# A change to a kernel

A Trainium2 kernel in raw Bass. Each change is traced through the code before it is run; then its result is given, and at the end why.

## The inputs

From the reference program:

~~~python
kernel_name = 'mk_adaln_attn_ffn_d1_seqx_r8_4a5e8a'
~~~

The reference program's inputs, by name, type and shape:

~~~text
x: float32 [32, 32, 256]
cond_2048: float32 [32, 256]
L0_cond_W_ih: float32 [256, 768]
L0_cond_W_hh: float32 [256, 768]
L0_cond_b_ih: float32 [768]
L0_cond_b_hh: float32 [768]
L0_attn_W_delta: float32 [256, 128]
L0_attn_W_dt: float32 [128, 256]
L0_attn_b_dt: float32 [256]
L0_attn_W_B: float32 [256, 16]
L0_attn_W_C: float32 [256, 16]
L0_attn_A_log: float32 [256, 16]
L0_attn_D: float32 [256]
L0_cond2_W_emb: float32 [256, 512]
L0_cond2_b_emb: float32 [512]
L0_cond2_g_norm: float32 [256]
L0_cond2_W_qkv: float32 [256, 768]
L0_cond2_g_q: float32 [16]
L0_cond2_g_k: float32 [16]
L0_cond2_W_out: float32 [256, 256]
L0_ffn_w1: float32 [1024, 256]
L0_ffn_b1: float32 [1024]
L0_ffn_ln_g: float32 [1024]
L0_ffn_ln_b: float32 [1024]
L0_ffn_w2: float32 [256, 1024]
L0_ffn_b2: float32 [256]
~~~

## The kernel

This version passes the check below. Parts that the changes do not touch are left out, as marked.

~~~python
from contextlib import ExitStack
import concourse.bass as bass
from concourse import mybir
F32 = mybir.dt.float32
BF16 = mybir.dt.bfloat16
ALU = mybir.AluOpType
ACT = mybir.ActivationFunctionType
AX = mybir.AxisListType
P = 128
B = 32
T = 32
D = 256
Q = D // P
N = 16
R = 128
TC = 4
NBLK = T // TC
STEP = Q * B
BLK = TC * STEP
W = STEP * N
PAD = TC
HEADS = 16
DH = D // HEADS
F = 1024
FK = F // P
TILES = B * T // P
MAGIC = 1.5 * 2.0 ** 23
EPS_Q, EPS_F = 1e-6, 1e-5
LEAST = 1e-5
def count(i, per, more):
    return i * per + more
def build(nc, t_in, out):
    with ExitStack() as ctx:
        def sb(name, shape, dt=F32):
            return ctx.enter_context(nc.sbuf_tensor(name, shape, dt))
        def pb(name, shape, dt=F32):
            return ctx.enter_context(nc.psum_tensor(name, shape, dt))
        def sem(name):
            return ctx.enter_context(nc.semaphore(name))
# ... lines 40 to 76 left out
        hg = sb("hg", [P, 2, TC, STEP])
# ... lines 78 to 89 left out
        delta_g = sb("delta_g", [P, 2, TC, STEP])
        u_g = sb("u_g", [P, 2, TC, STEP])
        decay = sb("decay", [P, 2, Q, N, 32])
        fed = sb("fed", [P, TC, Q, N, 32])
        kept = sb("kept", [P, Q, N, 32])
        state = sb("state", [P, 2, Q, N, 32])
        read = sb("read", [P, 2, TC, Q, N, 32])
        yT = sb("yT", [P, TC, Q, B])
        x2T = sb("x2T", [P, Q, B, PAD + T])
        banks = pb("banks", [P, 8, 512])
        gates = [banks[:, 0], banks[:, 1]]
# ... lines 101 to 104 left out
        unused_abs = kept[:].rearrange("p q n c -> p (q n c)")
        x2 = decay[:].rearrange("p k q n c -> p (k q n c)").rearrange("p (q c) -> p q c", q=Q)
        r1 = gi[:].rearrange("p t c -> p (t c)")
        sq = r1[:, 0:2048].rearrange("p (q c) -> p q c", q=Q)
# ... lines 109 to 126 left out
        xiT = w_hh[:].rearrange("p q j c -> p (q j c)")[:, 0:T * B].bitcast(BF16).rearrange("p (q c) -> p q c", q=Q)
        r4 = state[:].rearrange("p k q n c -> p (k q n c)")
        x_rnd = r4.rearrange("p (i c) -> p i c", i=TILES)
        x_int = w_ih[:].rearrange("p q c -> p (q c)")[:, 0:T * B].bitcast(BF16).rearrange("p (i c) -> p i c", i=TILES)
# ... lines 131 to 166 left out
        hg_ready = sem("hg_ready")
        dg_ready = sem("dg_ready")
        ug_ready = sem("ug_ready")
        dh_ready = sem("dh_ready")
        da_ready = sem("da_ready")
        decay_ready = sem("decay_ready")
        fed_ready = sem("fed_ready")
        kept_ready = sem("kept_ready")
        state_ready = sem("state_ready")
        read_ready = sem("read_ready")
        y_done = sem("y_done")
        yT_ready = sem("yT_ready")
        x2_ready = sem("x2_ready")
        stored = sem("stored")
        pad_ready = sem("pad_ready")
# ... lines 182 to 249 left out
        yt_psum = sem("yt_psum")
        yt_ready = sem("yt_ready")
        rt_psum = sem("rt_psum")
        res_ready = sem("res_ready")
        o_psum = sem("o_psum")
        out_ready = sem("out_ready")
        block = ctx.enter_context(nc.Block())
        LOADS_X = [(w_ih, "w_ih"), (cols, "cols")]
        LOADS = [(h_init, "h_init"), (ident, "ident"), (b_hn, "b_hn"), (w_hh, "w_hh"),
                 (w_delta, "w_delta"), (w_bc, "w_bc"), (w_dt, "w_dt"), (a_log, "a_log"), (eye, "eye")]
        LOADS_B = [(w_emb, "w_emb"), (mean_ones, "mean_ones"), (w_out, "w_out"),
                   (w_qkv, "w_qkv"), (head_ones, "head_ones")]
        PROJ = [(g, c0, cn) for c0, cn in ((0, 2 * TC * B), (256, 384), (640, 384)) for g in range(6)]
        AHEAD = 6
        PROJ_BANKS = ys + spare
        def projections(i, s):
            return range(AHEAD + 2 * s, AHEAD + 2 * s + 2) if i == 0 else range(AHEAD + 8 + s, AHEAD + 9 + s)
        DVE_TILES = ((0, 1), (4, 5))
        POOL_TILES = ((2, 3), (6, 7))
        def wait_normed(engine, i):
            half, n = i // 4, i % 2
            engine.wait_ge(yd_ready if i in DVE_TILES[half] else yp_ready, 2 * half + n + 1)
        @block.sync
        def _(sp):
            sp.dma_start(xT[:, :, 0:256], t_in["xT"][:, :, 0:256]).then_inc(loaded_x, 16)
            for tile, name in LOADS_X:
                sp.dma_start(tile[:], t_in[name]).then_inc(loaded_x, 16)
            for tile, name in LOADS:
                sp.dma_start(tile[:], t_in[name]).then_inc(loaded, 16)
            sp.dma_start(xT[:, :, 256:], t_in["xT"][:, :, 256:]).then_inc(loaded_xr, 16)
            sp.dma_start(w_raw, t_in["w12"]).then_inc(loaded_w, 16)
            for tile, name in LOADS_B:
                sp.dma_start(tile[:], t_in[name]).then_inc(loaded_b, 16)
            for tile, name in ((b1_all, "b1"), (ln_g_all, "ln_g"), (ln_b_all, "ln_b"), (b2_all, "b2")):
                sp.dma_start(tile[:], t_in[name].broadcast_to(list(tile.shape))).then_inc(loaded_b, 16)
            for i in range(TILES):
                sp.wait_ge(out_ready, i + 1)
                sp.dma_start(out[i * P:(i + 1) * P, :], outs[:, i, :]).then_inc(stored, 16)
            sp.wait_ge(stored, 16 * TILES)
        B_IH, B_HH, B_DT, D_SKIP, B_EMB, G_NORM, G_Q, G_K, EVEN = 0, 6, 12, 14, 16, 20, 22, 23, 24
        ALL_B = 16 * (len(LOADS_B) + 4)
        @block.tensor
        def _(pe):
            def project(k):
                g, c0, cn = PROJ[k]
                bank = PROJ_BANKS[k % 4]
                if k == AHEAD:
                    pe.wait_ge(loaded_xr, 16)
                if k >= 4:
                    pe.wait_ge(gi_sb, k - 3)
                for q in range(Q):
                    mm = pe.matmul(bank[:, 0:cn], w_ih[:, q, g * P:(g + 1) * P], xT[:, q, c0:c0 + cn],
                                   start=(q == 0), stop=(q == Q - 1))
                mm.then_inc(gi_psum, 1)
# ... lines 304 to 308 left out
            def gru(i, par, s):
                bank = gates[s % 2]
                if isinstance(i, int) and i == 0 and s == 0:
                    pe.wait_ge(gi_g, AHEAD)
                pe.matmul(bank[:, 0:3 * STEP], ident[:],
                          gi[:, bass.ds(i * TC + s, 1), 0:3 * STEP].rearrange("p o c -> p (o c)"),
                          start=True, stop=False)
                pe.wait_ge(h_ready, count(i, TC, s + 1))
                prev = hs[:, 1 - par, TC - 1] if s == 0 else hs[:, par, s - 1]
                for q in range(Q):
                    for j in range(4):
                        mm = pe.matmul(bank[32 * j:32 * j + 32, 0:3 * STEP], prev[:, q, :], w_hh[:, q, j, :],
                                       start=False, stop=(q == Q - 1))
                mm.then_inc(gates_ready, 1)
            def low_rank(i, par):
                bank = prep[1 - par]
                for q in range(Q):
                    pe.matmul(bank[:, 0:TC * 2 * N], w_bc[:, q, :], hs[:, 1 - par, :, q, :],
                              start=(q == 0), stop=(q == Q - 1))
                for q in range(Q):
                    mm = pe.matmul(bank[:, 384:512], w_delta[:, q, :], hs[:, 1 - par, :, q, :],
                                   start=(q == 0), stop=(q == Q - 1))
                mm.then_inc(low_psum, 1)
            def step_size(i, par):
                bank = prep[1 - par]
                pe.wait_ge(low_ready, count(i, 1, 0))
                pe.wait_ge(bc_ready, count(i, 1, 0))
                for q in range(Q):
                    mm = pe.matmul(bank[:, 128:384].rearrange("p (t q b) -> p t q b", t=TC, q=Q)[:, :, q, :],
                                   w_dt[:, q * P:(q + 1) * P], low[:], start=True, stop=True)
                mm.then_inc(v_psum, 1)
            def sum_states(i, par, s):
                bank = ys[1 - par]
                if s == 0:
                    pe.wait_ge(read_ready, count(i, 1, -1))
                    pe.wait_ge(read_pool, count(i, 3, -3))
                for n in range(s * N // TC, (s + 1) * N // TC):
                    mm = pe.matmul(bank[:, 0:BLK], ident[:],
                                   read[:, 1 - par, :, :, n, :].rearrange("p t q c -> p (t q) c"),
                                   start=(n == 0), stop=(n == N - 1))
                if s == TC - 1:
                    mm.then_inc(y_done, 1)
            def decay_rates(i, par, s):
                if s == 0:
                    pe.wait_ge(steps_ready, count(i, 4, -4))
                for q in range(Q):
                    pe.wait_ge(decay_ready, count(i, Q * TC, Q * s + q + 1 - 2 * Q * TC))
                    pe.matmul(spare[q][:], steps[:, par, s, q, :], rates[:, q].rearrange("p n c -> p (n c)"),
                              start=True, stop=True).then_inc(da_ready, 1)
            def modulation():
                pe.wait_ge(loaded_b, ALL_B)
                for c in range(2 * Q):
                    for q in range(Q):
                        pe.matmul(prep[1][:, c * B:(c + 1) * B], w_emb[:, q, c * P:(c + 1) * P], h_init[:, q, :],
                                  start=(q == 0), stop=(q == Q - 1))
                pe.wait_ge(wsum_ready, 4)
                for half in range(2):
                    mm = pe.matmul(prep[1][:, 4 * B:4 * B + 2], mean_ones[:], w_sum[:, half], start=(half == 0),
                                   stop=(half == 1))
                mm.then_inc(emb_psum, 1)
            def body(i, par, do_gru, do_prep, do_big, do_y):
                for s in range(TC):
                    if do_gru:
                        gru(i, par, s)
                    if isinstance(i, int) and i < 2:
                        for k in projections(i, s):
                            project(k)
                        if i == 1 and s == 0:
                            modulation()
                    if do_big and s == 0:
                        decay_rates(i, par, 0)
                    if do_y and s == 0:
                        sum_states(i, par, 0)
                    if s == 0 and do_prep:
                        if not do_gru:
                            pe.wait_ge(h_ready, T + 1)
                        low_rank(i, par)
                    if do_big and s + 1 < TC:
                        decay_rates(i, par, s + 1)
                    if s == 1 and do_prep:
                        step_size(i, par)
                    if do_y and s > 0:
                        sum_states(i, par, s)
            body(0, 0, True, False, False, False)
            body(1, 1, True, True, False, False)
            pe.wait_ge(gi_g, len(PROJ))
            pe.wait_ge(rates_ready, Q)
            with pe.Fori(1, NBLK // 2) as m:
                for par in range(2):
                    body(m * 2 + par, par, True, True, True, True)
            body(NBLK, 0, False, True, True, True)
            body(NBLK + 1, 1, False, False, True, True)
            body(NBLK + 2, 0, False, False, False, True)
            for n in range(2):
                for q in range(Q):
# ... lines 404 to 413 left out
            for c in range(2):
# ... lines 415 to 424 left out
                for half in range(Q):
                    pe.wait_ge(qksq_ready, 2 * c + half + 1)
                    for n in range(2):
                        mm = pe.matmul(banks[:, 4 + 2 * half + n], head_ones[:], sq[:, half, n * 512:(n + 1) * 512],
                                       start=True, stop=True)
                    mm.then_inc(qkss_psum, 1)
            pe.wait_ge(qkln_ready, 4)
# ... lines 432 to 438 left out
            def logits(i):
# ... lines 440 to 445 left out
                for half in range(Q):
                    for g in range(4):
                        for r in range(4):
                            c = i * P + 32 * r
                            mm = pe.matmul(banks[32 * r:32 * r + 32, 4 * (i % 2) + g, 64 * half:64 * half + 64],
                                           qT[32 * g:32 * g + 32, half, c:c + 32],
                                           k_split[32 * g:32 * g + 32, half, :, c:c + 32], start=True, stop=True)
                mm.then_inc(s_psum, 1)
            def values(i):
# ... lines 455 to 460 left out
                for half in range(Q):
                    for r in range(4):
                        for g in range(4):
                            f = half * P + 32 * g
                            mm = pe.matmul(banks[32 * g:32 * g + 32, 4 * (i % 2) + r, 64 * half:64 * half + 64],
                                           v_tok[32 * r:32 * r + 32, i, f:f + 32],
                                           p_of[32 * r:32 * r + 32, g, half, :], start=True, stop=True)
                mm.then_inc(pv_psum, 1)
            def project_out(i):
                pe.wait_ge(oT_ready, i + 1)
                for q in range(Q):
                    mm = pe.matmul(banks[:, 4 * (i % 2), 256:512], oT[:, i % 2, q, :], w_out[:, q, :],
                                   start=(q == 0), stop=(q == Q - 1))
                mm.then_inc(z_psum, 1)
# ... lines 475 to 481 left out
            def turn_x(i):
                if i % 4 == 0:
                    pe.wait_ge(xr2, i // 4 + 1)
                if i >= 2:
                    pe.wait_ge(xt_ready, i - 1)
                at = banks[:, 2 + i % 2, 0:P].bitcast(BF16)
                for q in range(Q):
                    mm = pe.transpose(at[:, q * P:(q + 1) * P], x_int[:, i, q * P:(q + 1) * P], ident_b[:])
                mm.then_inc(xt_psum, 1)
# ... lines 491 to 502 left out
            def turn_h(i):
                pe.wait_ge(yq2, i + 1)
                if i >= 2:
                    pe.wait_ge(yt_ready, i - 1)
                at = banks[:, i % 2].bitcast(BF16)
                for j in range(FK):
                    mm = pe.transpose(at[:, j * P:(j + 1) * P], y_int[:, i % 4, j * P:(j + 1) * P], ident_b[:])
                mm.then_inc(yt_psum, 1)
            def second_layer(i):
                pe.wait_ge(yt_ready, i + 1)
                if i >= 2:
                    pe.wait_ge(out_ready, i - 1)
                for j in range(FK):
                    mm = pe.matmul(banks[:, 2 + i % 2, 0:D], yiT[:, i % 4, j, :], w2i[:, j, :],
                                   start=(j == 0), stop=(j == FK - 1))
                mm.then_inc(o_psum, 1)
# ... lines 519 to 524 left out
        def _(act):
            def project(k):
                g, c0, cn = PROJ[k]
                act.wait_ge(gi_psum, k + 1)
                if k >= 4:
                    act.wait_ge(gi_g, k - 3)
                act.activation(giT[:, k % 4, 0:cn], PROJ_BANKS[k % 4][:, 0:cn], ACT.Identity,
                               bias=b_rzn[:, g:g + 1]).then_inc(gi_sb, 1)
# ... lines 533 to 538 left out
            def weight_sum(k):
                w, half = k // 2, k % 2
                if k == 0:
                    act.wait_ge(loaded_w, 16)
                else:
                    act.wait_ge(wsum_ready, k)
                act.activation(unused_abs, w_raw[:, w, half * 1024:(half + 1) * 1024], ACT.Abs,
                               accum_out=w_sum[:, half, w:w + 1]).then_inc(wsum_ready, 1)
            def gru_rz(i, s):
                act.wait_ge(gates_ready, count(i, TC, s + 1))
                act.activation(rz[:], gates[s % 2][:, 0:4 * B], ACT.Tanh, scale=0.5).then_inc(rz_ready, 1)
            def gru_n(i, s):
                act.wait_ge(npre_ready, count(i, TC, s + 1))
                act.activation(n_gate[:], n_pre[:], ACT.Tanh).then_inc(n_ready, 1)
            def exp_decay(i, s):
                for q in range(Q):
                    act.wait_ge(da_ready, count(i, Q * TC, Q * s + q + 1 - 2 * Q * TC))
                    if q == 0:
                        act.wait_ge(kept_ready, count(i, TC, s + 1 - 2 * TC))
                    act.activation(decay[:, s % 2, q].rearrange("p n c -> p (n c)"), spare[q][:], ACT.Exp,
                                   scale=-1.0).then_inc(decay_ready, 1)
            def copy_low(i, par):
                act.wait_ge(low_psum, count(i, 1, 0))
                act.activation(low[:], prep[1 - par][:, 384:512], ACT.Copy).then_inc(low_ready, 1)
                for q in range(Q):
                    to = x2T[:, q, :, bass.ds(i * TC + (PAD - TC), TC)].rearrange("p b t -> p t b")
                    act.activation(to, hs[:, 1 - par, :, q, :], ACT.Copy,
                                   scale=cols[:, D_SKIP + q:D_SKIP + q + 1]).then_inc(dh_ready, 1)
            def soft_exp(i, par):
                act.wait_ge(v_psum, count(i, 1, 0))
                for q in range(Q):
                    act.activation(sp_e[:, :, q, :],
                                   prep[1 - par][:, 128:384].rearrange("p (t q b) -> p t q b", t=TC, q=Q)[:, :, q, :],
                                   ACT.Exp, bias=cols[:, B_DT + q:B_DT + q + 1]).then_inc(spe_ready, 1)
            def soft_log(i, par):
                act.wait_ge(spm_ready, count(i, 1, 0))
                act.activation(sp_l[:], sp_e[:], ACT.Ln, bias=1.0).then_inc(spl_ready, 1)
            def spread_steps(i, par):
                act.wait_ge(delta_ready, count(i, 2, 0))
                if isinstance(i, int) and i == 1:
                    act.wait_ge(zeroed, 2)
                for j in range(4):
                    act.activation(steps[32 * j:32 * j + 32, 1 - par, :, :, 32 * j:32 * j + 32].rearrange("p t q b -> p (t q) b"),
                                   deltaT[32 * j:32 * j + 32].rearrange("p t q b -> p (t q) b"), ACT.Copy).then_inc(steps_ready, 1)
            def body(i, par, do_gru, do_prep, do_big):
                for s in range(TC):
                    if do_gru:
                        gru_rz(i, s)
                        gru_n(i, s)
                    if isinstance(i, int) and i < 2:
                        for k in projections(i, s):
                            project(k)
                    if isinstance(i, int) and i == 0 and s >= 2:
                        weight_sum(2 * s - 4)
                        weight_sum(2 * s - 3)
                    if do_big and s == 0:
                        exp_decay(i, 0)
                    if do_prep and s == 0:
                        copy_low(i, par)
                    if do_big and s + 1 < TC:
                        exp_decay(i, s + 1)
                    if do_prep and s == 1:
                        soft_exp(i, par)
                    if do_prep and s == 2:
                        soft_log(i, par)
                    if do_prep and s == 3:
                        spread_steps(i, par)
            body(0, 0, True, False, False)
            body(1, 1, True, True, False)
            with act.Fori(1, NBLK // 2) as m:
                for par in range(2):
                    body(m * 2 + par, par, True, True, True)
            body(NBLK, 0, False, True, True)
            body(NBLK + 1, 1, False, False, True)
            for q in range(Q):
                act.wait_ge(x2c_ready, q + 1)
# ... lines 615 to 639 left out
            def even_heads(i):
                act.wait_ge(pv_psum, i + 1)
                o_of = banks[:, 4 * (i % 2):4 * (i % 2) + 4, 0:128].rearrange("p r (h e c) -> p h e r c", h=Q, e=2)
                if i >= 2:
                    act.wait_ge(z_psum, i - 1)
                for half in range(Q):
                    act.activation(oT[:, i % 2, half].rearrange("p (r c) -> p r c", r=4), o_of[:, half, 0], ACT.Copy,
                                   scale=cols[:, EVEN:EVEN + 1]).then_inc(oe_ready, 1)
            def take_z(i):
                act.wait_ge(z_psum, i + 1)
                act.activation(z_tok[:, i], banks[:, 4 * (i % 2), 256:512], ACT.Copy).then_inc(zc_ready, 1)
                act.wait_ge(zc_ready, i + 1)
                if i >= 1:
                    act.wait_ge(zsq_ready, i)
                act.activation(x_rnd[:, 0], z_tok[:, i], ACT.Square, accum_out=st[:, 0, i:i + 1]).then_inc(zsq_ready, 1)
# ... lines 655 to 663 left out
            HALF = TILES // 2
# ... lines 665 to 671 left out
            def square(pair):
                for i in (2 * pair, 2 * pair + 1):
                    wait_normed(act, i)
                    if i >= 1:
                        act.wait_ge(ysq_ready, i)
                    act.activation(unused, h_act[:, i], ACT.Square, accum_out=st2[:, 3, i:i + 1]).then_inc(ysq_ready, 1)
            def scale_round(pair):
                act.wait_ge(ysc_ready, pair + 1)
                act.wait_ge(ymx_ready, 2 * pair + 2)
                for i in (2 * pair, 2 * pair + 1):
                    act.activation(h_act[:, i], h_act[:, i], ACT.Identity, scale=st2[:, 7, i:i + 1],
                                   bias=MAGIC).then_inc(yr_ready, 1)
            def copy_turned(pair):
                for i in (2 * pair, 2 * pair + 1):
                    act.wait_ge(yt_psum, i + 1)
                    act.activation(yiT[:, i % 4].rearrange("p j c -> p (j c)"), banks[:, i % 2].bitcast(BF16), ACT.Copy).then_inc(yt_ready, 1)
# ... lines 688 to 692 left out
        def _(dve):
            dve.wait_ge(loaded_x, 48)
            dve.tensor_tensor(b_rzn[:, 0:4], cols[:, B_IH:B_IH + 4], cols[:, B_HH:B_HH + 4], ALU.add).then_inc(bias_ready, 1)
            dve.tensor_copy(b_rzn[:, 4:6], cols[:, B_IH + 4:B_IH + 6]).then_inc(bias_ready, 1)
            def project(k):
                g, c0, cn = PROJ[k]
                dve.wait_ge(gi_sb, k + 1)
                at = (g if g < 4 else g + 2) * B
                dve.transpose(gi[:, c0 // B:(c0 + cn) // B, at:at + B],
                              giT[:, k % 4, 0:cn].rearrange("p (t b) -> p t b", b=B)).then_inc(gi_g, 1)
            dve.wait_ge(loaded, 16 * len(LOADS))
            dve.tensor_copy(hs[:, 1, TC - 1], h_init[:]).then_inc(h_ready, 1)
            dve.transpose(hg[:, 1, TC - 1, :], h_init[:].rearrange("p q b -> p (q b)")).then_inc(hg_ready, 1)
            dve.tensor_copy(gi[:, :, 2 * STEP:3 * STEP], b_hn[:].unsqueeze(1).broadcast_to([P, T, STEP])).then_inc(const_ready, 1)
            for k in range(AHEAD):
                project(k)
            def gru_mid(i, par, s):
                prev = hg[:, 1 - par, TC - 1] if s == 0 else hg[:, par, s - 1]
                dve.wait_ge(rz_ready, count(i, TC, s + 1))
                dve.scalar_tensor_tensor(r_hn[:], rz[:, 0:STEP], 1.0, gates[s % 2][:, 2 * STEP:3 * STEP], ALU.add,
                                         ALU.mult).then_inc(rhn_ready, 1)
                dve.tensor_scalar(z_rest[:], rz[:, STEP:2 * STEP], -0.5, 0.5, ALU.mult, ALU.add).then_inc(z_ready, 1)
                dve.wait_ge(hg_ready, count(i, TC, s + 1))
                dve.scalar_tensor_tensor(z_h2[:], rz[:, STEP:2 * STEP], 1.0, prev, ALU.add, ALU.mult).then_inc(z_ready, 1)
                dve.wait_ge(rhn_ready, count(i, TC, s + 1))
                dve.scalar_tensor_tensor(n_pre[:], r_hn[:], 0.5,
                                         gi[:, bass.ds(i * TC + s, 1), 3 * STEP:].rearrange("p o c -> p (o c)"),
                                         ALU.mult, ALU.add).then_inc(npre_ready, 1)
            def gru_end(i, par, s):
                dve.wait_ge(n_ready, count(i, TC, s + 1))
                dve.wait_ge(z_ready, count(i, 2 * TC, 2 * s + 2))
                dve.tensor_tensor(z_n[:], z_rest[:], n_gate[:], ALU.mult).then_inc(zn_ready, 1)
                if s == 0 and not (isinstance(i, int) and i < 2):
                    dve.wait_ge(v_psum, count(i, 1, -1))
                    dve.wait_ge(ug_ready, count(i, 1, -1))
                    dve.wait_ge(dh_ready, count(i, 2, -2))
                dve.wait_ge(zn_ready, count(i, TC, s + 1))
                dve.scalar_tensor_tensor(hg[:, par, s], z_h2[:], 0.5, z_n[:],
                                         ALU.mult, ALU.add).then_inc(hg_ready, 1)
                dve.wait_ge(hg_ready, count(i, TC, s + 2))
                dve.transpose(hs[:, par, s].rearrange("p q b -> p (q b)"), hg[:, par, s]).then_inc(h_ready, 1)
            def over_n(tile, s):
                return tile[:, s, :].rearrange("p (q c) -> p q c", q=Q).unsqueeze(2).broadcast_to([P, Q, N, 32])
            def states_of(par, s, which):
                at = 2 * N * s + N * which
                return bc[:, par, at:at + N].unsqueeze(1).broadcast_to([P, Q, N]).unsqueeze(3).broadcast_to([P, Q, N, 32])
            def feed(i, par, s):
                if s == 0:
                    dve.wait_ge(ug_ready, count(i, 1, -1))
                    dve.wait_ge(bc_ready, count(i, 1, -1))
                dve.wait_ge(state_ready, count(i, TC, s + 1 - 2 * TC))
                dve.tensor_tensor(fed[:, s], over_n(u_g[:, par], s), states_of(par, s, 0), ALU.mult).then_inc(fed_ready, 1)
            def keep(i, par, s):
                dve.wait_ge(decay_ready, count(i, Q * TC, Q * s + 2 * Q - 2 * Q * TC))
                dve.wait_ge(state_ready, count(i, TC, s - TC))
                dve.tensor_tensor(kept[:], decay[:, s % 2], state[:, (s + 1) % 2], ALU.mult).then_inc(kept_ready, 1)
            def read_out(i, par, s):
                dve.wait_ge(state_ready, count(i, TC, s + 1 - TC))
                dve.tensor_tensor(read[:, par, s], state[:, s % 2], states_of(par, s, 1), ALU.mult).then_inc(read_ready, 1)
            def turn_y(i, par):
                dve.wait_ge(y_done, count(i, 1, -1))
                if isinstance(i, int):
                    dve.wait_ge(x2_ready, i - 2)
                dve.transpose(yT[:].rearrange("p t q b -> p (t q b)"), ys[1 - par][:, 0:BLK]).then_inc(yT_ready, 1)
            def make_rates():
                dve.wait_ge(a_ready_s, 1)
                for q in range(Q):
                    dve.tensor_tensor(rates[:, q], a_pos[:, q].unsqueeze(2).broadcast_to([P, N, 32]),
                                      eye[:].unsqueeze(1).broadcast_to([P, N, 32]), ALU.mult).then_inc(rates_ready, 1)
            def set_up():
                dve.wait_ge(emb_psum, 1)
                for c in range(2 * Q):
                    dve.tensor_scalar(mod[:, c], prep[1][:, c * B:(c + 1) * B], cols[:, B_EMB + c:B_EMB + c + 1], None,
                                      ALU.add).then_inc(emb_taken, 1)
                dve.tensor_scalar(w_scale[:], prep[1][:, 4 * B:4 * B + 2], 1.0 / F, LEAST, ALU.mult, ALU.max).then_inc(emb_taken, 1)
                dve.wait_ge(emb_taken, 5)
                for q in range(Q):
                    dve.tensor_scalar(mod[:, q], mod[:, q], 1.0, cols[:, G_NORM + q:G_NORM + q + 1], ALU.add,
                                      ALU.mult).then_inc(mod_ready, 1)
                dve.reciprocal(w_inv[:], w_scale[:]).then_inc(winv_ready, 1)
# ... lines 773 to 776 left out
                for q in range(Q):
                    dve.tensor_tensor(w_out[:, q, q * P:(q + 1) * P], w_out[:, q, q * P:(q + 1) * P], ident[:], ALU.add).then_inc(small_ready, 1)
            def quantise_weight(step):
                for w, to in enumerate((w1i[:].rearrange("p q c -> p (q c)"), w2i[:].rearrange("p q c -> p (q c)"))):
                    if step == 0:
                        dve.wait_ge(winv_ready, 1)
                        op = dve.tensor_scalar(w_raw[:, w], w_raw[:, w], w_inv[:, w:w + 1], MAGIC, ALU.mult, ALU.add)
                    elif step == 1:
                        dve.wait_ge(wq_done, w + 1)
                        op = dve.tensor_scalar(w_raw[:, w], w_raw[:, w], -MAGIC, -1.0, ALU.add, ALU.max)
                    else:
                        dve.wait_ge(wq_done, w + 3)
                        op = dve.tensor_scalar(to, w_raw[:, w], 1.0, None, ALU.min)
                    op.then_inc(wq_done, 1)
            def body(i, par, do_gru, do_prep, do_big, do_y):
                if do_big:
                    feed(i, par, 0)
                for s in range(TC):
                    if do_gru:
                        gru_mid(i, par, s)
                    if do_prep and s == 2:
                        dve.wait_ge(spe_ready, count(i, 2, 0))
                        dve.tensor_scalar(sp_e[:], sp_e[:], 1e18, None, ALU.min).then_inc(spm_ready, 1)
                    if do_big and s + 1 < TC:
                        feed(i, par, s + 1)
                    if do_prep and s == 3:
                        dve.wait_ge(spl_ready, count(i, 1, 0))
                        for q in range(Q):
                            dve.scalar_tensor_tensor(
                                deltaT[:, :, q, :],
                                prep[1 - par][:, 128:384].rearrange("p (t q b) -> p t q b", t=TC, q=Q)[:, :, q, :],
                                cols[:, B_DT + q:B_DT + q + 1], sp_l[:, :, q, :], ALU.add, ALU.max).then_inc(delta_ready, 1)
                    if do_gru:
                        gru_end(i, par, s)
                    if do_prep and s == 3:
                        dve.wait_ge(delta_ready, count(i, 2, 0))
                        dve.transpose(delta_g[:, 1 - par].rearrange("p t c -> p (t c)"),
                                      deltaT[:].rearrange("p t q b -> p (t q b)")).then_inc(dg_ready, 1)
                    if isinstance(i, int) and i < 2:
                        for k in projections(i, s):
                            project(k)
                    if isinstance(i, int) and i == 0 and s == 3:
                        make_rates()
                    if isinstance(i, int) and i == 1:
                        if s == 0:
                            set_up()
                        else:
                            quantise_weight(s - 1)
                    if do_big:
                        keep(i, par, s)
                    if do_prep and s == 0:
                        dve.wait_ge(low_ready, count(i, 1, 0))
                        if not (isinstance(i, int) and i < 2):
                            dve.wait_ge(read_pool, count(i, 3, -3))
                        dve.transpose(bc[:, 1 - par], prep[1 - par][:, 0:TC * 2 * N]).then_inc(bc_ready, 1)
                    if do_big and s == 1:
                        read_out(i, par, 0)
                if do_y:
                    turn_y(i, par)
            body(0, 0, True, False, False, False)
            body(1, 1, True, True, False, False)
            dve.wait_ge(wq_done, 6)
            with dve.Fori(1, NBLK // 2) as m:
                for par in range(2):
                    body(m * 2 + par, par, True, True, True, True)
            body(NBLK, 0, False, True, True, True)
            body(NBLK + 1, 1, False, False, True, True)
            body(NBLK + 2, 0, False, False, False, True)
            dve.wait_ge(x2_ready, NBLK + 1)
            for q in range(Q):
                dve.tensor_tensor(x2[:, q].rearrange("p (b t) -> p b t", b=B), x2T[:, q, :, PAD:],
                                  xT[:, q].rearrange("p (t b) -> p b t", b=B), ALU.add).then_inc(x2c_ready, 1)
            dve.wait_ge(rt_psum, TILES)
            for h in range(2):
                dve.tensor_tensor(res[:, 4 * h:4 * h + 4], banks[:, 4 + 2 * h:6 + 2 * h].rearrange("p k (i c) -> p (k i) c", c=D),
                                  b2_all[:].unsqueeze(1).broadcast_to([P, 4, D]), ALU.add).then_inc(res_ready, 1)
            for q in range(Q):
                dve.wait_ge(xm_ready, q + 1)
                dve.wait_ge(rstd_ready, 1)
                dve.tensor_tensor(xn[:, q], xn[:, q], rstd, ALU.mult).then_inc(xr_ready, 1)
            for q in range(Q):
                dve.wait_ge(xr_ready, q + 1)
                shift = mod[:, Q + q].unsqueeze(2).broadcast_to([P, B, T])
                dve.tensor_tensor(xn[:, q].rearrange("p (b t) -> p b t", b=B), xn[:, q].rearrange("p (b t) -> p b t", b=B),
                                  shift, ALU.add).then_inc(xn_ready, 1)
            dve.wait_ge(small_ready, 6)
            for c in range(2):
# ... lines 864 to 873 left out
            def less_max(i):
                s_of = banks[:, 4 * (i % 2):4 * (i % 2) + 4, 0:128].rearrange("p g (h c) -> p g h c", c=32)
                dve.wait_ge(s_psum, i + 1)
                dve.tensor_reduce(mx[:, i].rearrange("p (g h) -> p g h", g=4), s_of, AX.X, ALU.max).then_inc(mx_ready, 1)
                dve.wait_ge(mx_ready, i + 1)
                dve.tensor_tensor(e_all[:, i].rearrange("p (g h c) -> p g h c", g=4, c=32), s_of,
                                  mx[:, i].rearrange("p (g h) -> p g h", g=4).unsqueeze(3).broadcast_to([P, 4, 4, 32]),
                                  ALU.subtract).then_inc(sub_ready, 1)
            def invert_sums(i):
                dve.wait_ge(exp_ready, i + 1)
                dve.tensor_reduce(den[:, i], e_all[:, i].rearrange("p (h c) -> p h c", c=32), AX.X, ALU.add).then_inc(den_ready, 1)
                dve.wait_ge(den_ready, i + 1)
                dve.reciprocal(den[:, i], den[:, i]).then_inc(inv_ready, 1)
            def turn_probs(i):
                dve.wait_ge(p_ready, i + 1)
                if i >= 4:
                    dve.wait_ge(pv_psum, i - 3)
                dve.transpose(pT[:, i % 4], e_all[:, i]).then_inc(pT_ready, 1)
            def odd_heads(i):
                dve.wait_ge(oe_ready, 2 * i + 2)
                o_of = banks[:, 4 * (i % 2):4 * (i % 2) + 4, 0:128].rearrange("p r (h e c) -> p h e r c", h=Q, e=2)
                for half in range(Q):
                    to = oT[:, i % 2, half].rearrange("p (r c) -> p r c", r=4)
                    last = dve.scalar_tensor_tensor(to, o_of[:, half, 1], cols[:, EVEN + 1:EVEN + 2], to, ALU.mult, ALU.add)
                last.then_inc(oT_ready, 1)
            def largest_z(i):
                dve.wait_ge(zc_ready, i + 1)
                dve.tensor_reduce(st[:, 1, i:i + 1], z_tok[:, i], AX.X, ALU.max, apply_absolute_value=True).then_inc(zmx_ready, 1)
            AFTER = 2
            for i in range(TILES):
# ... lines 904 to 918 left out
            dve.wait_ge(zmx_ready, TILES)
            dve.tensor_scalar(st[:, 2], st[:, 0], 1.0 / D, EPS_F, ALU.mult, ALU.add).then_inc(c0, 1)
            dve.wait_ge(c0p, 1)
            dve.tensor_tensor(st[:, 4], st[:, 1], st[:, 3], ALU.mult).then_inc(c0, 1)
# ... lines 923 to 930 left out
            for i in range(TILES):
                dve.tensor_scalar(x_rnd[:, i], z_tok[:, i], st[:, 7, i:i + 1], MAGIC, ALU.mult, ALU.add).then_inc(xr1, 1)
                if i % 4 == 3:
                    dve.wait_ge(xr1, i + 1)
                    dve.tensor_scalar(x_int[:, i - 3:i + 1], x_rnd[:, i - 3:i + 1], -MAGIC, None, ALU.add).then_inc(xr2, 1)
            for i in range(TILES):
                dve.wait_ge(h_psum, i + 1)
                k = 4 + 2 * (i % 2)
                dve.scalar_tensor_tensor(h_act[:, i], banks[:, k:k + 2].rearrange("p k c -> p (k c)"), st[:, 6, i:i + 1],
                                         b1_all[:], ALU.mult, ALU.add).then_inc(hb_ready, 1)
            def two(k, pair):
                return st2[:, k, 2 * pair:2 * pair + 2]
            def moments(half):
# ... lines 944 to 952 left out
                dve.tensor_scalar(st2[:, 0, tiles[0]:tiles[-1] + 1], mv[:, tiles[0]:tiles[-1] + 1, 1], EPS_F, None,
                                  ALU.add).then_inc(var_ready, 1)
            def normalise_for_pool(half):
                dve.wait_ge(rv_ready, half + 1)
                for i in POOL_TILES[half]:
                    dve.tensor_scalar(h_act[:, i], h_act[:, i], mv[:, i, 0:1], st2[:, 1, i:i + 1], ALU.subtract,
                                      ALU.mult).then_inc(xh_ready, 1)
            def normalise(half):
                for k, i in enumerate(DVE_TILES[half]):
                    dve.scalar_tensor_tensor(h_act[:, i], h_act[:, i], mv[:, i, 0:1], ln_g_all[:], ALU.subtract,
                                             ALU.mult).then_inc(yg_ready, 1)
                for k, i in enumerate(DVE_TILES[half]):
                    dve.wait_ge(yg_ready, 2 * half + k + 1)
                    dve.scalar_tensor_tensor(h_act[:, i], h_act[:, i], st2[:, 1, i:i + 1], ln_b_all[:], ALU.mult,
                                             ALU.add).then_inc(yd_ready, 1)
            def largest(pair):
                for i in (2 * pair, 2 * pair + 1):
                    wait_normed(dve, i)
                    dve.tensor_reduce(st2[:, 4, i:i + 1], h_act[:, i], AX.X, ALU.max, apply_absolute_value=True).then_inc(ymx_ready, 1)
            def mean_square(pair):
                dve.wait_ge(ysq_ready, 2 * pair + 2)
                dve.tensor_scalar(two(3, pair), two(3, pair), 1.0 / F, EPS_F, ALU.mult, ALU.add).then_inc(ms_ready, 1)
            def token_scales(pair):
                dve.wait_ge(rm_ready, pair + 1)
                dve.wait_ge(ymx_ready, 2 * pair + 2)
                dve.tensor_tensor(two(4, pair), two(4, pair), two(5, pair), ALU.mult).then_inc(yq1, 1)
                dve.wait_ge(yq1, 4 * pair + 1)
                dve.tensor_scalar(two(4, pair), two(4, pair), LEAST, None, ALU.max).then_inc(yq1, 1)
                dve.wait_ge(yq1, 4 * pair + 2)
                dve.reciprocal(two(7, pair), two(4, pair)).then_inc(yq1, 1)
                dve.tensor_scalar(two(6, pair), two(4, pair), 1.0 / 127.0, w_scale[:, 1:2], ALU.mult, ALU.mult).then_inc(yq1, 1)
                dve.wait_ge(yq1, 4 * pair + 4)
                dve.scalar_tensor_tensor(two(7, pair), two(7, pair), 127.0, two(5, pair), ALU.mult, ALU.mult).then_inc(ysc_ready, 1)
            def to_integers(pair):
                for i in (2 * pair, 2 * pair + 1):
                    dve.wait_ge(yr_ready, i + 1)
                    if i >= 4:
                        dve.wait_ge(yt_psum, i - 3)
                    dve.tensor_scalar(y_int[:, i % 4], h_act[:, i], -MAGIC, None, ALU.add).then_inc(yq2, 1)
            def finish(pair):
                for i in (2 * pair, 2 * pair + 1):
                    dve.wait_ge(o_psum, i + 1)
                    dve.scalar_tensor_tensor(outs[:, i], banks[:, 2 + i % 2, 0:D], st2[:, 6, i:i + 1], res[:, i], ALU.mult,
                                             ALU.add).then_inc(out_ready, 1)
            for step, which in ((moments, 0), (normalise_for_pool, 0), (normalise, 0), (largest, 0),
                                (moments, 1), (mean_square, 0), (normalise_for_pool, 1), (largest, 1), (token_scales, 0),
                                (mean_square, 1), (normalise, 1), (token_scales, 1), (to_integers, 0), (largest, 2),
                                (mean_square, 2), (to_integers, 1), (finish, 0), (token_scales, 2), (largest, 3),
                                (finish, 1), (mean_square, 3), (to_integers, 2), (token_scales, 3), (finish, 2),
                                (to_integers, 3), (finish, 3)):
                step(which)
        @block.gpsimd
        def _(pool):
            for s in range(TC):
                pool.memset(state[:, 1, :, s * (N // TC):(s + 1) * (N // TC)], 0.0).then_inc(state_ready, 1)
            for par in range(2):
                pool.memset(steps[:, par], 0.0).then_inc(zeroed, 1)
            pool.memset(read[:, 1, 0], 0.0).then_inc(read_ready, 1)
            for s in range(1, TC):
                pool.memset(read[:, 1, s], 0.0).then_inc(read_pool, 1)
            for q in range(Q):
                pool.memset(decay[:, 1, q], 0.0).then_inc(decay_ready, 1)
            for h in range(2):
                pool.memset(state[:, 0, h, 0:1], 0.0).then_inc(kept_ready, 1)
            pool.memset(half_m[:], -0.5).then_inc(pad_ready, 1)
            pool.memset(x2T[:, :, :, 0:PAD], 0.0).then_inc(pad_ready, 1)
            pool.wait_ge(pad_ready, 2)
            def add_fed(i, par, s):
                pool.wait_ge(kept_ready, count(i, TC, s + 3 - 2 * TC))
                pool.wait_ge(fed_ready, count(i, TC, s + 1 - 2 * TC))
                if s == 2:
                    pool.wait_ge(read_ready, count(i, 1, 0))
                pool.tensor_tensor(state[:, s % 2], kept[:], fed[:, s], ALU.add).then_inc(state_ready, 1)
            def read_out(i, par, s):
                if s == 1:
                    pool.wait_ge(bc_ready, count(i, 1, -1))
                pool.wait_ge(state_ready, count(i, TC, s + 1 - TC))
                c = bc[:, par, 2 * N * s + N:2 * N * s + 2 * N].unsqueeze(1).broadcast_to([P, Q, N])
                pool.tensor_tensor(read[:, par, s], state[:, s % 2], c.unsqueeze(3).broadcast_to([P, Q, N, 32]),
                                   ALU.mult).then_inc(read_pool, 1)
            def body(i, par, do_prep, do_big, do_y):
                if do_big:
                    add_fed(i, par, 0)
                    add_fed(i, par, 1)
                    read_out(i, par, 1)
                    add_fed(i, par, 2)
                    read_out(i, par, 2)
                if do_prep:
                    pool.wait_ge(dg_ready, count(i, 1, 0))
                    pool.tensor_tensor(u_g[:, 1 - par], delta_g[:, 1 - par], hg[:, 1 - par], ALU.mult).then_inc(ug_ready, 1)
                if do_big:
                    add_fed(i, par, 3)
                    read_out(i, par, 3)
                if do_y:
                    pool.wait_ge(yT_ready, count(i, 1, -1))
                    pool.wait_ge(dh_ready, count(i, 2, -4))
                    to = x2T[:, :, :, bass.ds(i * TC + (PAD - 3 * TC), TC)].rearrange("p q b t -> p (q b) t")
                    pool.tensor_tensor(to, yT[:].rearrange("p t q b -> p (q b) t"), to, ALU.add).then_inc(x2_ready, 1)
            body(1, 1, True, False, False)
            with pool.Fori(1, NBLK // 2) as m:
                for par in range(2):
                    body(m * 2 + par, par, True, True, True)
            body(NBLK, 0, True, True, True)
            body(NBLK + 1, 1, False, True, True)
            body(NBLK + 2, 0, False, False, True)
            for q in range(Q):
                pool.wait_ge(x2c_ready, q + 1)
                pool.tensor_tensor(xn[:, q].rearrange("p (b t) -> p b t", b=B), x2[:, q].rearrange("p (b t) -> p b t", b=B),
                                   mod[:, q].unsqueeze(2).broadcast_to([P, B, T]), ALU.mult).then_inc(xm_ready, 1)
            for i in range(TILES):
                pool.wait_ge(inv_ready, i + 1)
                e_of = e_all[:, i].rearrange("p (h c) -> p h c", c=32)
                pool.tensor_tensor(e_of, e_of, den[:, i].unsqueeze(2).broadcast_to([P, HEADS, 32]), ALU.mult).then_inc(p_ready, 1)
            pool.wait_ge(c0, 1)
            pool.tensor_tensor(st[:, 3], st[:, 2], half_m[:], ALU.pow).then_inc(c0p, 1)
            def inverse_roots(done, n, ready, from_row, to_row, at):
                pool.wait_ge(done, n)
                pool.tensor_tensor(st2[:, to_row, at], st2[:, from_row, at], half_m[:, at], ALU.pow).then_inc(ready, 1)
            def of_variances(half):
                inverse_roots(var_ready, half + 1, rv_ready, 0, 1, slice(half * TILES // 2, (half + 1) * TILES // 2))
            def of_squares(pair):
                inverse_roots(ms_ready, pair + 1, rm_ready, 3, 5, slice(2 * pair, 2 * pair + 2))
            def gain_and_bias(n):
                i = (POOL_TILES[0] + POOL_TILES[1])[n]
                pool.wait_ge(xh_ready, n + 1)
                pool.tensor_tensor(h_act[:, i], h_act[:, i], ln_g_all[:], ALU.mult).then_inc(pg_ready, 1)
                pool.wait_ge(pg_ready, n + 1)
                pool.tensor_tensor(h_act[:, i], h_act[:, i], ln_b_all[:], ALU.add).then_inc(yp_ready, 1)
            for step, which in ((of_variances, 0), (gain_and_bias, 0), (gain_and_bias, 1), (of_variances, 1), (of_squares, 0),
                                (gain_and_bias, 2), (of_squares, 1), (gain_and_bias, 3), (of_squares, 2), (of_squares, 3)):
                step(which)
def lay_out(inputs):
# ... lines 1085 to 1087 left out
    def rows(w):
        return w.reshape(-1, P, w.shape[1]).transpose(1, 0, 2)
    def columns(v):
        return v.reshape(-1, P).T
    return {
# ... lines 1093 to 1098 left out
        "cols": np.concatenate([columns(g[k]) for k in ("L0_cond_b_ih", "L0_cond_b_hh", "L0_attn_b_dt", "L0_attn_D", "L0_cond2_b_emb",
                                                          "L0_cond2_g_norm")]
                               + [np.tile(g["L0_cond2_g_q"], P // DH)[:, None], np.tile(g["L0_cond2_g_k"], P // DH)[:, None],
# ... lines 1102 to 1110 left out
        "eye": np.tile(np.eye(32, dtype=np.float32), (4, 1)),
    }
def kernel(**inputs):
    import numpy as np
    import concourse.bacc as bacc
    from concourse.bass_utils import run_bass_kernel_spmd
    nc = bacc.Bacc("TRN2", target_bir_lowering=False, num_devices=1)
    arrays = {f"in_{k}": np.ascontiguousarray(v) for k, v in lay_out(inputs).items()}
    t_in = {k[3:]: nc.dram_tensor(k, a.shape, mybir.dt.from_np(a.dtype), kind="ExternalInput").ap()
            for k, a in arrays.items()}
    out = nc.dram_tensor("out_0", (B * T, D), F32, kind="ExternalOutput").ap()
    build(nc, t_in, out)
    r = run_bass_kernel_spmd(nc, [arrays], core_ids=[0])
    return r.results[0]["out_0"].reshape(B, T, D)
~~~

## The check

Each version is built for the chip and then run in the instruction-level simulator with its race detector on. The run must end, and the outputs must be finite and agree with the reference within bounds. A version can fail by a data race, a semaphore race, a deadlock, NaN or inf, wrong values, a read of memory that it has not written, or a refusal by the build. The simulator fills memory that was never written with NaN and refuses most reads of bytes that still belong to an earlier tile.

## Change 1, to the kernel above

~~~diff
--- before.py
+++ after.py
@@ -262,6 +262,7 @@
         PROJ = [(g, c0, cn) for c0, cn in ((0, 2 * TC * B), (256, 384), (640, 384)) for g in range(6)]
         AHEAD = 6
         PROJ_BANKS = ys + spare
+        SUM_FROM = (0, 0, 3, 8, N)
         def projections(i, s):
             return range(AHEAD + 2 * s, AHEAD + 2 * s + 2) if i == 0 else range(AHEAD + 8 + s, AHEAD + 9 + s)
         DVE_TILES = ((0, 1), (4, 5))
@@ -339,10 +340,10 @@
                 mm.then_inc(v_psum, 1)
             def sum_states(i, par, s):
                 bank = ys[1 - par]
-                if s == 0:
+                if s == 1:
                     pe.wait_ge(read_ready, count(i, 1, -1))
                     pe.wait_ge(read_pool, count(i, 3, -3))
-                for n in range(s * N // TC, (s + 1) * N // TC):
+                for n in range(SUM_FROM[s], SUM_FROM[s + 1]):
                     mm = pe.matmul(bank[:, 0:BLK], ident[:],
                                    read[:, 1 - par, :, :, n, :].rearrange("p t q c -> p (t q) c"),
                                    start=(n == 0), stop=(n == N - 1))
@@ -377,8 +378,6 @@
                             modulation()
                     if do_big and s == 0:
                         decay_rates(i, par, 0)
-                    if do_y and s == 0:
-                        sum_states(i, par, 0)
                     if s == 0 and do_prep:
                         if not do_gru:
                             pe.wait_ge(h_ready, T + 1)
@@ -751,9 +750,12 @@
                 dve.tensor_tensor(read[:, par, s], state[:, s % 2], states_of(par, s, 1), ALU.mult).then_inc(read_ready, 1)
             def turn_y(i, par):
                 dve.wait_ge(y_done, count(i, 1, -1))
-                if isinstance(i, int):
-                    dve.wait_ge(x2_ready, i - 2)
+                dve.wait_ge(x2_ready, count(i, 1, -1))
                 dve.transpose(yT[:].rearrange("p t q b -> p (t q b)"), ys[1 - par][:, 0:BLK]).then_inc(yT_ready, 1)
+                dve.wait_ge(yT_ready, count(i, 1, -1))
+                dve.wait_ge(dh_ready, count(i, 2, -4))
+                to = x2T[:, :, :, bass.ds(i * TC + (PAD - 3 * TC), TC)].rearrange("p q b t -> p (q b) t")
+                dve.tensor_tensor(to, yT[:].rearrange("p t q b -> p (q b) t"), to, ALU.add).then_inc(x2_ready, 1)
             def make_rates():
                 dve.wait_ge(a_ready_s, 1)
                 for q in range(Q):
@@ -812,6 +814,8 @@
                         dve.wait_ge(delta_ready, count(i, 2, 0))
                         dve.transpose(delta_g[:, 1 - par].rearrange("p t c -> p (t c)"),
                                       deltaT[:].rearrange("p t q b -> p (t q b)")).then_inc(dg_ready, 1)
+                        dve.wait_ge(dg_ready, count(i, 1, 0))
+                        dve.tensor_tensor(u_g[:, 1 - par], delta_g[:, 1 - par], hg[:, 1 - par], ALU.mult).then_inc(ug_ready, 1)
                     if isinstance(i, int) and i < 2:
                         for k in projections(i, s):
                             project(k)
@@ -842,7 +846,7 @@
             body(NBLK, 0, False, True, True, True)
             body(NBLK + 1, 1, False, False, True, True)
             body(NBLK + 2, 0, False, False, False, True)
-            dve.wait_ge(x2_ready, NBLK + 1)
+            dve.wait_ge(x2_ready, NBLK + 2)
             for q in range(Q):
                 dve.tensor_tensor(x2[:, q].rearrange("p (b t) -> p b t", b=B), x2T[:, q, :, PAD:],
                                   xT[:, q].rearrange("p (t b) -> p b t", b=B), ALU.add).then_inc(x2c_ready, 1)
@@ -1016,6 +1020,7 @@
                 pool.memset(state[:, 0, h, 0:1], 0.0).then_inc(kept_ready, 1)
             pool.memset(half_m[:], -0.5).then_inc(pad_ready, 1)
             pool.memset(x2T[:, :, :, 0:PAD], 0.0).then_inc(pad_ready, 1)
+            pool.memset(yT[:], 0.0).then_inc(x2_ready, 1)
             pool.wait_ge(pad_ready, 2)
             def add_fed(i, par, s):
                 pool.wait_ge(kept_ready, count(i, TC, s + 3 - 2 * TC))
@@ -1030,31 +1035,19 @@
                 c = bc[:, par, 2 * N * s + N:2 * N * s + 2 * N].unsqueeze(1).broadcast_to([P, Q, N])
                 pool.tensor_tensor(read[:, par, s], state[:, s % 2], c.unsqueeze(3).broadcast_to([P, Q, N, 32]),
                                    ALU.mult).then_inc(read_pool, 1)
-            def body(i, par, do_prep, do_big, do_y):
-                if do_big:
-                    add_fed(i, par, 0)
-                    add_fed(i, par, 1)
-                    read_out(i, par, 1)
-                    add_fed(i, par, 2)
-                    read_out(i, par, 2)
-                if do_prep:
-                    pool.wait_ge(dg_ready, count(i, 1, 0))
-                    pool.tensor_tensor(u_g[:, 1 - par], delta_g[:, 1 - par], hg[:, 1 - par], ALU.mult).then_inc(ug_ready, 1)
-                if do_big:
-                    add_fed(i, par, 3)
-                    read_out(i, par, 3)
-                if do_y:
-                    pool.wait_ge(yT_ready, count(i, 1, -1))
-                    pool.wait_ge(dh_ready, count(i, 2, -4))
-                    to = x2T[:, :, :, bass.ds(i * TC + (PAD - 3 * TC), TC)].rearrange("p q b t -> p (q b) t")
-                    pool.tensor_tensor(to, yT[:].rearrange("p t q b -> p (q b) t"), to, ALU.add).then_inc(x2_ready, 1)
-            body(1, 1, True, False, False)
+            def body(i, par):
+                add_fed(i, par, 0)
+                add_fed(i, par, 1)
+                read_out(i, par, 1)
+                add_fed(i, par, 2)
+                read_out(i, par, 2)
+                add_fed(i, par, 3)
+                read_out(i, par, 3)
             with pool.Fori(1, NBLK // 2) as m:
                 for par in range(2):
-                    body(m * 2 + par, par, True, True, True)
-            body(NBLK, 0, True, True, True)
-            body(NBLK + 1, 1, False, True, True)
-            body(NBLK + 2, 0, False, False, True)
+                    body(m * 2 + par, par)
+            body(NBLK, 0)
+            body(NBLK + 1, 1)
             for q in range(Q):
                 pool.wait_ge(x2c_ready, q + 1)
                 pool.tensor_tensor(xn[:, q].rearrange("p (b t) -> p b t", b=B), x2[:, q].rearrange("p (b t) -> p b t", b=B),
~~~

### Trace

1. The diff, hunk by hunk.
 - `SUM_FROM = (0, 0, 3, 8, N)` is a new Python tuple.
 - `sum_states`: the waits on `read_ready` and `read_pool` move to `s == 1`; the n-range comes from `SUM_FROM`; bank `ys[1 - par]`.
 - PE `body`: the call at s = 0 goes.
 - `turn_y`: waits on `x2_ready`, and now also adds `yT` into `x2T`, on DVE.
 - DVE `body`, s = 3: waits on `dg_ready` and writes `u_g`.
 - The final DVE wait on `x2_ready` goes from NBLK+1 to NBLK+2.
 - Pool: memset of `yT` increments `x2_ready`.
 - Pool `body`: the `u_g` and `x2T` work goes, with the waits on `dg_ready`, `yT_ready` and `dh_ready`; bodies 1 and NBLK+2 go.

2. Does the matmul split cover 16 values of n once? s = 1 gives 0..2, s = 2 gives 3..7, s = 3 gives 8..15. `start` falls on n = 0 and `stop` on n = 15, and `y_done` is attached at s = 3, where `mm` is n = 15. PE `body` still calls `sum_states` for `s > 0`. Complete.

3. Waits of the moved group. `read_ready` starts at 1 and DVE `read_out` runs for i = 2..9, so it equals i after body i. `read_pool` starts at 3 and equals 3i after body i. `sum_states(i)` waits for i-1 and 3i-3: 1 and 3 at i = 2, 4 and 12 at i = 5, 9 and 27 at i = 10. Every value is reached, and from i = 3 each names the reads of body i-1.

4. Did anything at s = 0 on PE lean on the old early wait? `low_rank(i)` writes `prep[1 - par]` and reads `hs[1 - par]`. `gru(i, 0)` before it waits for `h_ready` 4i+1, which is `gru_end(i-1, 3)`. DVE reached that after its `deltaT` and `bc` reads of i-2; ACT's soft_exp(i-2) lies behind `spm_ready`. At i = 8 the wait `h_ready, T + 1` = 33 is the same increment. `decay_rates` has its own `steps_ready` and `decay_ready` waits. Nothing depended on it.

5. Bank reuse. `sum_states(i)` overwrites the bank that `turn_y(i-2)` read. The wait for `read_ready` i-1 is an increment by DVE's `read_out(i-1, 0)`. Before it DVE now passes a wait for `x2_ready` i-2, met only when the add of body i-2 has completed, for example in `turn_y(i-1)`? That one comes later in body i-1, so it does not serve.

6. Correction to step 5: the right link is inside `turn_y(i-2)` itself. After the transpose, `dve.wait_ge(yT_ready, count(i, 1, -1))` holds DVE until that transpose has completed. Everything DVE issues later, `read_out(i-1, 0)` included, follows it. The bank read is therefore finished before PE restarts the bank. At i = 2 the bank was a projection bank, and PE waits for `gi_g` 18 before the loop. The line that makes the bank list is left out; no allocation changes.

7. Does Pool overwrite `read` too early, now that its `yT_ready` wait is gone? `read_out(i+1, ·)` on Pool writes `read[:, 1 - par]`, which `sum_states(i)` reads. Pool first passes `add_fed(i+1, 0)`, waiting for `kept_ready` 4(i+1)-5 = 4i-1. The semaphore starts at 2, and keep(j, s) takes it to 4j-5+s, so 4i-1 is exactly keep(i+1, 0). DVE issues that after `turn_y(i)`, which waited for `y_done` i-1, the stop matmul of `sum_states(i)`. For i = 2: `y_done` 1, then keep(3, 0) giving 7, then Pool writes. Ordered.

8. Other Pool hazards after the removals. `add_fed(i, 2)` overwrites `state[0]` and keeps its `read_ready` wait. `add_fed(i, 3)` overwrites `state[1]`, read by Pool's `read_out(i, 1)` on the same partitions; by the Trainium skill's GPSIMD page each core finishes its share of an instruction before starting the next, and both work lane by lane on native partitions. In addition `kept_ready` for keep(i, 3) needs `state_ready` of `add_fed(i, 2)`, issued after that read. `feed` waits for `state_ready` 4i+s-7, which is add_fed(i-1, s). The `bc` rewrite still waits for `read_pool` 3i-3. These hold.

9. `u_g` on DVE. `dg_ready` is i after body i's transpose, starting at i = 1, so the wait for i guards `delta_g`. The `hg[:, 1 - par]` blocks come from body i-1 and were waited for through `hg_ready`; at i = 8, `gru_end(7, 3)` waited for 33. Body i+1 overwrites `hg[:, 1 - par, 0]` only after `ug_ready` i. `feed(i+1, ·)` waits for the same i. `u_g` runs for i = 1..8, and `feed(9)` needs 8. The old reader of `u_g[:, 1 - par]`, `feed(i-1, ·)`, finished before Pool's add_fed(i-1, 3), whose `state_ready` DVE awaited in keep(i, 0). Operands are same-shaped SBUF tiles at partition 0, legal for DVE.

10. `x2_ready` counts. The Pool memset gives 1. `turn_y` runs for i = 2..10 and leaves i. Its entry wait is i-1: 1 at i = 2, 4 at i = 5, 9 at i = 10. The last value is 10 = NBLK+2, equal to the new final wait. Could two engines' increments race for a value? Pool's is awaited before DVE's first, and each later one follows the previous, so no value has two fillers. The `yT_ready` wait of i-1 is also exact.

11. `x2T` ranges. Columns start at 4i-8: 0 at i = 2 (the pad), 4 at i = 3, 32 at i = 10, ending at 36 = PAD+T. ACT writes column 4j in body j; `dh_ready` is 2j, and the wait 2i-4 names j = i-2, up to 16. ACT's concurrent writes go to other columns. The dynamic slice keeps its old form, and (q b) merges at stride 36 into 64 rows of 4; `yT` matches with 64 by 4.

12. Is the pad zeroed before DVE reads it at i = 2? Its memset increments `pad_ready`, for which DVE never waits. Pool passes `pool.wait_ge(pad_ready, 2)` before any `add_fed`, however, and DVE's keep(2, 1) waits for `state_ready` 5, which is add_fed(2, 0). That precedes `turn_y(2)`, so the write is ordered without relying on issue order. The `yT` memset is ordered by `x2_ready` 1.

13. A cycle of waits? DVE blocks in `turn_y(i)` on PE's s = 3 sums. These need gru(i, 3), released by gru_end(i, 2), and Pool's reads of i-1, released by keeps and feeds of body i-1. PE's `decay_rates(i, 3)` at s = 2 needs ACT exps, whose `kept_ready` wait at s = 1 is met by keeps already issued. `step_size(i)` at s = 1 needs `low_ready` i and `bc_ready` i; the latter comes from DVE body i, s = 0, which needs only Pool's body i-1. DVE's waits on its own semaphores follow their producers. No cycle appears.

14. Weighing. No fault was found. The riskiest new access is DVE's read of the `x2T` pad, closed by `pool.wait_ge(pad_ready, 2)` with keep's `state_ready` wait; next is Pool's rewrite of `read`, closed by `kept_ready` after `turn_y`. The forecast is that the version passes, with small doubt left for the omitted lines.

Verdict before the run: it passes the check (chance of passing: 91 in 100).

### Result

The version failed with a semaphore race.

~~~text
SemaphoreRace: Activation (I-1665) waits for semaphore $136 kept_ready >= 2, which can be met by Pool (I-3165) (incremented it to 2) and also by DVE (I-2379) (incremented it to 3): on hardware the wait may pass after either.
~~~

## Trying a fix

ACT's wait is in `exp_decay(2, 1)`: `kept_ready` 8+2-8 = 2, counting Pool's two memsets. DVE's increment to 3 is `keep(2, 0)`. It needs `decay_ready` 4, met by `exp_decay(2, 0)`, which waited only for `kept_ready` 1, and `state_ready` 4, the first Pool memsets. So it follows neither Pool's second `kept_ready` increment nor ACT's wait. Before, `feed(2, 0)` waited for `ug_ready` 1 from Pool's body 1, behind all those memsets; moving the `u_g` multiply to DVE cut that link. `x2_ready` comes only in `turn_y(2)`, too late. The repair can place DVE's first `keep` after both memsets. One wait for 2 before the DVE loop does so directly; `read_ready` and `decay_ready` still have such links.

~~~diff
--- before.py
+++ after.py
@@ -841,4 +841,5 @@
             body(1, 1, True, True, False, False)
             dve.wait_ge(wq_done, 6)
+            dve.wait_ge(kept_ready, 2)
             with dve.Fori(1, NBLK // 2) as m:
                 for par in range(2):
~~~

Every DVE increment of `kept_ready` now follows Pool's second, so ACT's waits for 1 and 2 can no longer be confused with a later count. The new wait is exact, because only DVE raises the semaphore past 2. Pool's memsets wait for nothing printed that depends on DVE, so no deadlock is expected. The remaining risk is a second race hidden by the first, likely only in left-out lines that leaned on Pool's old position. Chance of passing: 88 in 100.

The patched version passed the check.

The run confirms that one DVE wait for both setup memsets is enough for the check; no chip run was made. The patch cures the fault and keeps the whole change. It gives up only a start of block 2 on DVE before those memsets end, much as the kernel before the change did. The forecast's "waits for 1 and 2" is too wide: the wait for 1 was already safe, since `keep(2, 0)` follows it. Placing `keep(2, 0)` after ACT's wait for 2 would also remove the race.

## Why change 1 failed

The rule, for increments of 1 as here: an increment that a wait did not count must be ordered after that wait or after the increments that it counted. It follows from what a wait for at least a count can see. Before the change, Pool's `u_g` increment gave the second order.

By the printed code, the early pass harms no data: this first use of `decay[:, 1]` has no earlier reader, and its memset is already ordered.

The trace in hindsight. Step 9 stopped short. It accepted DVE's `ug_ready` increment in place of Pool's and checked only the data of `u_g`, `delta_g` and `hg`. It assumed that the old wait ordered nothing else.

Step 7 says of `kept_ready` "The semaphore starts at 2", which takes both memsets as complete. Step 10 asked whether two engines could race for a value, but only for `x2_ready`. Step 12 found DVE's link to the end of Pool's setup in `keep(2, 1)`, one keep after the unprotected increment in `keep(2, 0)`.

Step 13 holds for the wait it follows: at loop s = 1 ACT issues `exp_decay(i, 2)`, whose `kept_ready` wait is 4i-5, which is `keep(i, 0)`. It does not look at `exp_decay(i, 1)`, issued at loop s = 0. For i = 2 that wait is meant for a memset; from i = 3 it is 4i-6, which is `keep(i-1, 3)`. Its clause "needs only Pool's body i-1" fits Pool's part alone: in the loop, DVE also waits for ACT's `decay_ready` and `low_ready` before that `bc_ready`. Step 14 then looked for the remaining risk in data accesses, not in a count. Writing out `count(i, Q * TC, Q * s + 2 * Q - 2 * Q * TC)` and `count(i, TC, s - TC)` at i = 2, s = 0 would have shown the gap.

To carry over. When a change moves an increment from one engine to another, list every increment that the old cross-engine wait also ordered. For each semaphore that two engines raise, show that every increment a wait does not count comes after that wait or after the increments it counts.
